# Re-timing the softmax-share joining and the scaling of the attention partials in the fused perceiver layer's unit schedule

A Trainium2 kernel in Tile, reviewed for correctness before it was run.

## The reference

~~~python
import numpy as np
import jax
import jax.numpy as jnp
def _softmax(x, axis=-1):
    return jax.nn.softmax(x, axis=axis)
def _gelu(x):
    return jax.nn.gelu(x, approximate=True)
def _silu(x):
    return jax.nn.silu(x)
def _sigmoid(x):
    return jax.nn.sigmoid(x)
def _layernorm(x, axis=-1, eps=1e-05):
    m = jnp.mean(x, axis=axis, keepdims=True)
    v = jnp.var(x, axis=axis, keepdims=True)
    return (x - m) / jnp.sqrt(v + eps)
def _scatter_add(tgt, idx, src, axis=0):
    return tgt.at[idx].add(src)
def _segment_sum(src, seg, n):
    return jax.ops.segment_sum(src, seg, n)
kernel_name = 'mk_perceiver_d1_seqx_r2_d12919'
def setup_inputs(seed: int=0):
    np.random.seed(seed)
    _w = jnp.asarray
    def _rec_inputs():
        import jax
        import jax.numpy as jnp
        _rk = jax.random.key(seed)
        x = -9.806e-05 + 1 * jax.random.normal(jax.random.fold_in(_rk, 1), (16, 128, 512), jnp.float32)
        _lenS = 128 - jax.random.randint(jax.random.fold_in(_rk, 7), (16,), 0, max(1, 128 // 4) + 1, jnp.int32)
        _lenS2 = 2048 - jax.random.randint(jax.random.fold_in(_rk, 8), (16,), 0, max(1, 2048 // 4) + 1, jnp.int32)
        _ctx_1024P = jax.random.normal(jax.random.fold_in(_rk, 11), (16, 16, 512), jnp.float32)
        _ctx_1024c = jax.random.dirichlet(jax.random.fold_in(_rk, 511), 0.3 * jnp.ones((16,), jnp.float32), (16, 2048))
        _ctx_1024t = jnp.einsum('bsk,bkd->bsd', _ctx_1024c, _ctx_1024P)
        _ctx_1024t = _ctx_1024t * jax.lax.rsqrt(jnp.mean(jnp.square(_ctx_1024t)) + 1e-12) * 0.953939
        ctx_1024 = -1.52775e-05 + 0.999936 * (_ctx_1024t + 0.3 * jax.random.normal(jax.random.fold_in(_rk, 611), (16, 2048, 512), jnp.float32))
        return (x, ctx_1024)
    x, ctx_1024 = _rec_inputs()
    def _L0_xattn_setup():
        import jax, jax.numpy as jnp
        import numpy as np
        D_MODEL = 512
        N_HEADS = 16
        HEAD_DIM = D_MODEL // N_HEADS
        key = jax.random.key(seed)
        ks = jax.random.split(key, 10)
        B, NQ, S = (8, 64, 2048)
        inv = 1.0 / np.sqrt(D_MODEL)
        inp = {'queries': jax.random.normal(ks[0], (B, NQ, D_MODEL), dtype=jnp.float32), 'context': jax.random.normal(ks[1], (B, S, D_MODEL), dtype=jnp.float32), 'wq': jax.random.normal(ks[2], (D_MODEL, D_MODEL), dtype=jnp.float32) * inv, 'bq': jnp.zeros((D_MODEL,), dtype=jnp.float32), 'wk': jax.random.normal(ks[3], (D_MODEL, D_MODEL), dtype=jnp.float32) * inv, 'bk': jnp.zeros((D_MODEL,), dtype=jnp.float32), 'wv': jax.random.normal(ks[4], (D_MODEL, D_MODEL), dtype=jnp.float32) * inv, 'bv': jnp.zeros((D_MODEL,), dtype=jnp.float32), 'wo': jax.random.normal(ks[5], (D_MODEL, D_MODEL), dtype=jnp.float32) * inv, 'bo': jnp.zeros((D_MODEL,), dtype=jnp.float32)}
        return inp
    _L0_xattn_all = _L0_xattn_setup()
    _L0_xattn_in = {k: v for k, v in _L0_xattn_all.items() if k in ('wq', 'bq', 'wk', 'bk', 'wv', 'bv', 'wo', 'bo')}
    del _L0_xattn_all
    def _L0_attn_setup():
        import jax, jax.numpy as jnp
        import numpy as np
        B_, L_, DM, DS, DFF = (2, 512, 512, 16, 2048)
        DI = 2 * DM
        DTR = (DM + 15) // 16
        K = 4
        def _rmsnorm(x, w, eps=1e-06):
            return x * jax.lax.rsqrt(jnp.mean(x * x, axis=-1, keepdims=True) + eps) * w
        def _causal_dw_conv(x, w, b):
            xp = jnp.pad(x, ((0, 0), (K - 1, 0), (0, 0)))
            out = jax.lax.conv_general_dilated(xp.transpose(0, 2, 1), w[:, None, :], window_strides=(1,), padding='VALID', dimension_numbers=('NCL', 'OIL', 'NCL'), feature_group_count=x.shape[-1])
            return out.transpose(0, 2, 1) + b
        def _mamba(Z, in_proj_w, conv_w, conv_b, x_proj_w, dt_proj_w, dt_proj_b, A_log, D, out_proj_w):
            xz = jnp.einsum('bld,ed->ble', Z, in_proj_w)
            x, z = jnp.split(xz, 2, axis=-1)
            x = jax.nn.silu(_causal_dw_conv(x, conv_w, conv_b))
            x_dbl = jnp.einsum('bld,ed->ble', x, x_proj_w)
            dt, Bm, Cm = jnp.split(x_dbl, [DTR, DTR + DS], axis=-1)
            dt = jax.nn.softplus(jnp.einsum('blr,dr->bld', dt, dt_proj_w) + dt_proj_b)
            A = -jnp.exp(A_log)
            deltaA = jnp.exp(dt[..., None] * A)
            deltaBx = dt[..., None] * Bm[:, :, None, :] * x[..., None]
            def step(h, xs):
                dA, dBx, C = xs
                h = dA * h + dBx
                y = jnp.einsum('bdn,bn->bd', h, C)
                return (h, y)
            h0 = jnp.zeros((Z.shape[0], DI, DS), Z.dtype)
            xs = (deltaA.transpose(1, 0, 2, 3), deltaBx.transpose(1, 0, 2, 3), Cm.transpose(1, 0, 2))
            _, ys = jax.lax.scan(step, h0, xs)
            y = ys.transpose(1, 0, 2) + x * D
            y = y * jax.nn.silu(z)
            return jnp.einsum('bld,ed->ble', y, out_proj_w)
        key = jax.random.key(seed)
        ks = jax.random.split(key, 12)
        r = lambda k, s: jax.random.normal(k, s, dtype=jnp.float32) * 0.02
        return {'Z': jax.random.normal(ks[0], (B_, L_, DM), dtype=jnp.float32), 'in_proj_w': r(ks[1], (2 * DI, DM)), 'conv_w': r(ks[2], (DI, K)), 'conv_b': jnp.zeros((DI,), jnp.float32), 'x_proj_w': r(ks[3], (DTR + 2 * DS, DI)), 'dt_proj_w': r(ks[4], (DI, DTR)), 'dt_proj_b': jax.random.uniform(ks[5], (DI,), jnp.float32, -4.0, -2.0), 'A_log': jnp.log(jnp.tile(jnp.arange(1, DS + 1, dtype=jnp.float32), (DI, 1))), 'D': jnp.ones((DI,), jnp.float32), 'out_proj_w': r(ks[6], (DM, DI)), 'mlp_w1': r(ks[7], (DFF, DM)), 'mlp_b1': jnp.zeros((DFF,), jnp.float32), 'mlp_w2': r(ks[8], (DM, DFF)), 'mlp_b2': jnp.zeros((DM,), jnp.float32), 'norm1_w': jnp.ones((DM,), jnp.float32)}
    _L0_attn_all = _L0_attn_setup()
    _L0_attn_in = {k: v for k, v in _L0_attn_all.items() if k in ('in_proj_w', 'conv_w', 'conv_b', 'x_proj_w', 'dt_proj_w', 'dt_proj_b', 'A_log', 'D', 'out_proj_w', 'mlp_w1', 'mlp_b1', 'mlp_w2', 'mlp_b2', 'norm1_w')}
    del _L0_attn_all
    def _L0_ffn_setup():
        import jax, jax.numpy as jnp
        import numpy as np
        E = 8
        K = 2
        D = 512
        B, N = (4, 2048)
        DC = 256
        key = jax.random.key(seed)
        ks = jax.random.split(key, 6)
        x = jax.random.normal(ks[0], (B, N, D), jnp.float32)
        cond = jax.random.normal(ks[1], (B, N, DC), jnp.float32)
        mask = jnp.ones((B, N), jnp.float32)
        W_shared = jax.random.normal(ks[2], (D, D), jnp.float32) * 0.02
        W_expert = jax.random.normal(ks[3], (D, D), jnp.float32) * 0.02
        W_gate = jax.random.normal(ks[4], (D, E - 1), jnp.float32) * 0.02
        bias = jnp.zeros((D,), jnp.float32)
        return dict(x=x, cond=cond, mask=mask, W_shared=W_shared, W_expert=W_expert, W_gate=W_gate, bias=bias)
    _L0_ffn_all = _L0_ffn_setup()
    _L0_ffn_in = {k: v for k, v in _L0_ffn_all.items() if k in ('cond', 'mask', 'W_shared', 'W_expert', 'W_gate', 'bias')}
    del _L0_ffn_all
    return {'x': x, 'ctx_1024': ctx_1024, 'L0_xattn_wq': _L0_xattn_in['wq'], 'L0_xattn_bq': _L0_xattn_in['bq'], 'L0_xattn_wk': _L0_xattn_in['wk'], 'L0_xattn_bk': _L0_xattn_in['bk'], 'L0_xattn_wv': _L0_xattn_in['wv'], 'L0_xattn_bv': _L0_xattn_in['bv'], 'L0_xattn_wo': _L0_xattn_in['wo'], 'L0_xattn_bo': _L0_xattn_in['bo'], 'L0_attn_in_proj_w': _L0_attn_in['in_proj_w'], 'L0_attn_conv_w': _L0_attn_in['conv_w'], 'L0_attn_conv_b': _L0_attn_in['conv_b'], 'L0_attn_x_proj_w': _L0_attn_in['x_proj_w'], 'L0_attn_dt_proj_w': _L0_attn_in['dt_proj_w'], 'L0_attn_dt_proj_b': _L0_attn_in['dt_proj_b'], 'L0_attn_A_log': _L0_attn_in['A_log'], 'L0_attn_D': _L0_attn_in['D'], 'L0_attn_out_proj_w': _L0_attn_in['out_proj_w'], 'L0_attn_mlp_w1': _L0_attn_in['mlp_w1'], 'L0_attn_mlp_b1': _L0_attn_in['mlp_b1'], 'L0_attn_mlp_w2': _L0_attn_in['mlp_w2'], 'L0_attn_mlp_b2': _L0_attn_in['mlp_b2'], 'L0_attn_norm1_w': _L0_attn_in['norm1_w'], 'L0_ffn_cond': _L0_ffn_in['cond'], 'L0_ffn_mask': _L0_ffn_in['mask'], 'L0_ffn_W_shared': _L0_ffn_in['W_shared'], 'L0_ffn_W_expert': _L0_ffn_in['W_expert'], 'L0_ffn_W_gate': _L0_ffn_in['W_gate'], 'L0_ffn_bias': _L0_ffn_in['bias']}
def reference(x, ctx_1024, L0_xattn_wq, L0_xattn_bq, L0_xattn_wk, L0_xattn_bk, L0_xattn_wv, L0_xattn_bv, L0_xattn_wo, L0_xattn_bo, L0_attn_in_proj_w, L0_attn_conv_w, L0_attn_conv_b, L0_attn_x_proj_w, L0_attn_dt_proj_w, L0_attn_dt_proj_b, L0_attn_A_log, L0_attn_D, L0_attn_out_proj_w, L0_attn_mlp_w1, L0_attn_mlp_b1, L0_attn_mlp_w2, L0_attn_mlp_b2, L0_attn_norm1_w, L0_ffn_cond, L0_ffn_mask, L0_ffn_W_shared, L0_ffn_W_expert, L0_ffn_W_gate, L0_ffn_bias):
    import jax
    import jax.numpy as jnp
    def _L0_xattn_ref(queries, context, wq, bq, wk, bk, wv, bv, wo, bo):
        import jax, jax.numpy as jnp
        import numpy as np
        D_MODEL = 512
        N_HEADS = 16
        HEAD_DIM = D_MODEL // N_HEADS
        B, NQ, D = queries.shape
        S = context.shape[1]
        H, HD = (N_HEADS, HEAD_DIM)
        scale = HD ** (-0.5)
        q = queries @ wq.T + bq
        k = context @ wk.T + bk
        v = context @ wv.T + bv
        q = q.reshape(B, NQ, H, HD).transpose(0, 2, 1, 3)
        k = k.reshape(B, S, H, HD).transpose(0, 2, 1, 3)
        v = v.reshape(B, S, H, HD).transpose(0, 2, 1, 3)
        attn = jnp.einsum('bhnd,bhsd->bhns', q, k) * scale
        attn = jax.nn.softmax(attn, axis=-1)
        out = jnp.einsum('bhns,bhsd->bhnd', attn, v)
        out = out.transpose(0, 2, 1, 3).reshape(B, NQ, D)
        return out @ wo.T + bo
    def _L0_attn_ref(Z, in_proj_w, conv_w, conv_b, x_proj_w, dt_proj_w, dt_proj_b, A_log, D, out_proj_w, mlp_w1, mlp_b1, mlp_w2, mlp_b2, norm1_w):
        import jax, jax.numpy as jnp
        import numpy as np
        B_, L_, DM, DS, DFF = (2, 512, 512, 16, 2048)
        DI = 2 * DM
        DTR = (DM + 15) // 16
        K = 4
        def _rmsnorm(x, w, eps=1e-06):
            return x * jax.lax.rsqrt(jnp.mean(x * x, axis=-1, keepdims=True) + eps) * w
        def _causal_dw_conv(x, w, b):
            xp = jnp.pad(x, ((0, 0), (K - 1, 0), (0, 0)))
            out = jax.lax.conv_general_dilated(xp.transpose(0, 2, 1), w[:, None, :], window_strides=(1,), padding='VALID', dimension_numbers=('NCL', 'OIL', 'NCL'), feature_group_count=x.shape[-1])
            return out.transpose(0, 2, 1) + b
        def _mamba(Z, in_proj_w, conv_w, conv_b, x_proj_w, dt_proj_w, dt_proj_b, A_log, D, out_proj_w):
            xz = jnp.einsum('bld,ed->ble', Z, in_proj_w)
            x, z = jnp.split(xz, 2, axis=-1)
            x = jax.nn.silu(_causal_dw_conv(x, conv_w, conv_b))
            x_dbl = jnp.einsum('bld,ed->ble', x, x_proj_w)
            dt, Bm, Cm = jnp.split(x_dbl, [DTR, DTR + DS], axis=-1)
            dt = jax.nn.softplus(jnp.einsum('blr,dr->bld', dt, dt_proj_w) + dt_proj_b)
            A = -jnp.exp(A_log)
            deltaA = jnp.exp(dt[..., None] * A)
            deltaBx = dt[..., None] * Bm[:, :, None, :] * x[..., None]
            def step(h, xs):
                dA, dBx, C = xs
                h = dA * h + dBx
                y = jnp.einsum('bdn,bn->bd', h, C)
                return (h, y)
            h0 = jnp.zeros((Z.shape[0], DI, DS), Z.dtype)
            xs = (deltaA.transpose(1, 0, 2, 3), deltaBx.transpose(1, 0, 2, 3), Cm.transpose(1, 0, 2))
            _, ys = jax.lax.scan(step, h0, xs)
            y = ys.transpose(1, 0, 2) + x * D
            y = y * jax.nn.silu(z)
            return jnp.einsum('bld,ed->ble', y, out_proj_w)
        y = _mamba(Z, in_proj_w, conv_w, conv_b, x_proj_w, dt_proj_w, dt_proj_b, A_log, D, out_proj_w)
        Z_mam = _rmsnorm(y + Z, norm1_w)
        h = jax.nn.gelu(jnp.einsum('bld,fd->blf', Z_mam, mlp_w1) + mlp_b1, approximate=False)
        mlp = jnp.einsum('blf,df->bld', h, mlp_w2) + mlp_b2
        return _rmsnorm(mlp + Z_mam, norm1_w)
    def _L0_ffn_ref(x, cond, mask, W_shared, W_expert, W_gate, bias):
        import jax, jax.numpy as jnp
        import numpy as np
        E = 8
        K = 2
        D = 512
        B, N = (4, 2048)
        DC = 256
        b, n, d = x.shape
        T = b * n
        xf = x.reshape(T, d)
        scores = jax.nn.softmax(xf @ W_gate, axis=-1)
        expert_weights, _ = jax.lax.top_k(scores, K)
        expert_weights = expert_weights / expert_weights.sum(-1, keepdims=True)
        expert_indices = (jnp.arange(T * K) % E).reshape(T, K)
        te = expert_indices.reshape(-1)
        w = expert_weights.reshape(-1)
        capacity = K * T // E
        order = jnp.argsort(te, stable=True)
        sorted_e = te[order]
        hist = jnp.bincount(te, length=E)
        starts = jnp.concatenate([jnp.zeros((1,), hist.dtype), jnp.cumsum(hist)[:-1]])
        pos = jnp.arange(T * K) - starts[sorted_e]
        valid = pos < capacity
        dest = jnp.where(valid, sorted_e * capacity + pos, E * capacity)
        tok = order // K
        gathered = jnp.zeros((E * capacity + 1, d), x.dtype).at[dest].set(xf[tok])
        gathered = gathered[:-1]
        y = gathered @ W_expert.T
        contrib = w[order][:, None] * y[jnp.minimum(dest, E * capacity - 1)]
        moe_out = jnp.zeros((T, d), x.dtype).at[tok].add(jnp.where(valid[:, None], contrib, 0.0))
        shared = xf @ W_shared.T
        out = (shared + moe_out + bias).reshape(b, n, d)
        return out
    x = x + _L0_xattn_ref(_layernorm(x, axis=-1), ctx_1024, L0_xattn_wq, L0_xattn_bq, L0_xattn_wk, L0_xattn_bk, L0_xattn_wv, L0_xattn_bv, L0_xattn_wo, L0_xattn_bo)
    x = x + _L0_attn_ref(_layernorm(x, axis=-1), L0_attn_in_proj_w, L0_attn_conv_w, L0_attn_conv_b, L0_attn_x_proj_w, L0_attn_dt_proj_w, L0_attn_dt_proj_b, L0_attn_A_log, L0_attn_D, L0_attn_out_proj_w, L0_attn_mlp_w1, L0_attn_mlp_b1, L0_attn_mlp_w2, L0_attn_mlp_b2, L0_attn_norm1_w)
    x = x + _L0_ffn_ref(_layernorm(x, axis=-1), L0_ffn_cond, L0_ffn_mask, L0_ffn_W_shared, L0_ffn_W_expert, L0_ffn_W_gate, L0_ffn_bias)
    return x
_drawn_inputs = setup_inputs
def setup_inputs(seed=0):
    import zlib
    import numpy as np
    out = dict(_drawn_inputs(seed))
    spreads = {'L0_xattn_bq': (0.0, 0.451),
     'L0_xattn_bk': (0.0, 0.8),
     'L0_xattn_bv': (0.0, 0.1),
     'L0_xattn_bo': (0.0, 0.1),
     'L0_attn_conv_b': (0.0, 0.8),
     'L0_attn_D': (1.0, 0.6),
     'L0_attn_mlp_b1': (0.0, 0.357),
     'L0_attn_mlp_b2': (0.0, 0.1),
     'L0_attn_norm1_w': (1.0, 0.2),
     'L0_ffn_bias': (0.0, 0.1)}
    factors = {'L0_attn_in_proj_w': 8.0,
     'L0_attn_conv_w': 8.0,
     'L0_attn_x_proj_w': 8.0,
     'L0_attn_dt_proj_w': 8.0,
     'L0_attn_dt_proj_b': 8.0,
     'L0_attn_A_log': 8.0,
     'L0_attn_out_proj_w': 8.0,
     'L0_ffn_W_gate': 8.0}
    for name, (base, spread) in spreads.items():
        noise = np.random.default_rng([zlib.crc32(name.encode()), seed]).standard_normal(out[name].shape)
        drawn = base * np.exp(spread * noise) if base else spread * noise
        out[name] = jnp.asarray(drawn.astype(out[name].dtype))
    for name, factor in factors.items():
        out[name] = (out[name] * factor).astype(out[name].dtype)
    return out
~~~

## The kernel before

This version deadlocked:

~~~text
DeadlockException: Deadlock detected!
Tile c11_7_2098 (needed by I-2099, InstDMACopy from kernel.py::117) is waiting for a slot of tag 'c11' of pool 'att' (bufs=2); all of that tag's slots are held by c11_5_1429, c11_6_1755.
Tile avs1_0_2019 (needed by I-2020, InstTensorCopy from kernel.py::289) is waiting for a slot of tag 'avs' of pool 'keep' (bufs=4); all of that tag's slots are held by avs0_0_673, avs0_1_993, avs0_2_1345, avs0_3_1684.
If the tiles on a line above must be live at the same time, raise bufs= for their tag or give some of them another tag.
  line 1130, in kernel: with tile.TileContext(nc) as tc:
~~~

Parts that the change does not touch are left out, as marked.

~~~python
from contextlib import ExitStack
import concourse.bass as bass
import concourse.tile as tile
from concourse import mybir
from concourse._compat import with_exitstack
from concourse.masks import make_identity
FP = mybir.dt.float32
AF = mybir.ActivationFunctionType
ALU = mybir.AluOpType
AX = mybir.AxisListType
PSUM = bass.MemoryType.PSUM
DRAM = bass.MemoryType.DRAM
P = 128
B, NQ, D, S = 16, 128, 512, 2048
H, HD = 16, 32
KC = D // P
SB = S // 512
DI, DS, DTR = 1024, 16, 32
EC = DI // P
DFF = 2048
FC = DFF // P
GB = 2
GT = GB * NQ
WS = 6
MB = 2
MT = MB * NQ
NE = 7
NH = 4
@with_exitstack
def perceiver_layer(ctx: ExitStack, tc: tile.TileContext, a: dict, out: bass.AP):
    nc = tc.nc
    const = ctx.enter_context(tc.tile_pool(name="const", bufs=1))
    dram = ctx.enter_context(tc.tile_pool(name="dram", bufs=1, space=DRAM))
    ident = const.tile([P, P], FP, tag="ident", name="ident")
    make_identity(nc, ident)
    def const_in(name, shape):
        t = const.tile(shape, FP, tag=name, name=name)
        nc.gpsimd.dma_start(t, a[name])
        return t
    def row_in(pool, name):
        t = pool.tile([P, D], FP, tag=name, name=name)
        nc.gpsimd.dma_start(t, a[name].partition_broadcast(P))
        return t
    x1d = dram.tile([B, NQ, D], FP, tag="x1d", name="x1d")
    zd = [dram.tile([NQ, D], FP, tag=f"zd{b}", name=f"zd{b}") for b in range(B)]
    xnd = [dram.tile([NQ, D], FP, tag=f"xnd{b}", name=f"xnd{b}") for b in range(B)]
    bcd = [dram.tile([2 * DS, GT], FP, tag=f"bcd{g}", name=f"bcd{g}") for g in range(B // GB)]
    mv = const.tile([P, B, 2], FP, tag="mv", name="mv")
    rstd = const.tile([P, B], FP, tag="rstd", name="rstd")
    mvz = const.tile([P, B, 2], FP, tag="mvz", name="mvz")
    def moments(pool, dst, src):
        st = pool.tile([P, 6], FP, tag="st", name="st", bufs=4)
# ... lines 53 to 58 left out
    def root_first(pool, src, eps):
        n = src.shape[1]
        v, y, t = (pool.tile([P, MB], FP, tag=k, name=k)[:, 0:n] for k in ("rv", "ry", "rt"))
# ... lines 62 to 76 left out
    NG = B // GB
    NU = B * SB * 4
    LAG = 22
    Z_GATES = (20, 22, 25, 34, 36, 38, 40, 50)
    NF = B // MB
    with ExitStack() as es:
        acon = es.enter_context(tc.tile_pool(name="acon", bufs=1))
        keep = es.enter_context(tc.tile_pool(name="keep", bufs=2))
        ssm = es.enter_context(tc.tile_pool(name="ssm", bufs=2))
        psum = es.enter_context(tc.tile_pool(name="psum", bufs=1, space=PSUM))
        att = es.enter_context(ExitStack())
        pool = att.enter_context(tc.tile_pool(name="att", bufs=2))
        es.enter_context(tc.manual_schedule())
        def acon_in(name, shape, src=None):
            t = acon.tile(shape, FP, tag=name, name=name)
            nc.gpsimd.dma_start(t, a[name] if src is None else src)
            return t
        banks = [psum.tile([P, 512], FP, tag=f"s{j}", name=f"bank{j}") for j in range(4)]
        avp = psum.tile([P, 4, P], FP, tag="av", name="avp")
        hst = psum.tile([P, NH // 2, GT], FP, tag="h0", name="hst")
        pa = psum.tile([P, 2, 256], FP, tag="pa", name="pa")
        pc = psum.tile([P, 2, 256], FP, tag="pc", name="pc")
# ... lines 99 to 110 left out
        def load_ctx(g, names=("c00", "c10", "c11", "c01")):
            for n in names:
                j, c = int(n[1]), int(n[2])
                t = pool.tile(
# ... lines 115 to 123 left out
        def load_w(i, b):
            for c in range(KC):
                t = ssm.tile([P, KC, P], FP, tag="ws", name=f"wqo{i}_{b}_{c}", bufs=WS)
# ... lines 127 to 131 left out
        def load_x(b):
            t = keep.tile([P, D], FP, tag="x", name=f"x{b}", bufs=4)
            nc.sync.dma_start(t, a["x"][b])
            xts[b] = t
        def reload_x(b):
            t = keep.tile([P, D], FP, tag="x", name=f"xn{b}", bufs=4)
# ... lines 138 to 141 left out
        FACTORS = {
# ... lines 143 to 150 left out
        def load_factors(of, i):
            for o, j, name in ((0, 0, "a11"), (0, 1, "a12"), (1, 1, "a22"), (1, 0, "s3")):
                t = pool.tile([P, 2, 256], FP, tag=of + name, name=of + name, bufs=1)
# ... lines 154 to 157 left out
        def weight_sums(of):
            a11, a12, a22, s3 = (wfac[of, n] for n in ("a11", "a12", "a22", "s3"))
            for n in ("s1", "s2", "s4"):
                wfac[of, n] = pool.tile([P, 2, 256], FP, tag=of + n, name=of + n, bufs=1)
# ... lines 162 to 166 left out
        def ctx_sums(g, names):
            b11, b12, b21, b22 = (ctx_t[g, j, c] for j in range(2) for c in range(2))
            for n in names:
                t = pool.tile([P, 2, 256], FP, tag=n, name=f"{n}_{g}", bufs=1)
# ... lines 171 to 192 left out
        def k_sum(g, o, c, pc, x):
            for r in range(2):
                hg = 2 * o + r
                if (g, hg) not in kts:
                    kts[g, hg] = pool.tile(
# ... lines 198 to 206 left out
        def v_sum(g, o, c, pc, x):
            t = pool.tile([P, 2, 256], FP, tag=f"v{o}{c}", name=f"v{g}_{o}{c}", bufs=1)
# ... lines 209 to 217 left out
        def hold(key, g, pa, tag):
            t = pool.tile([P, 2, 256], FP, tag=tag, name=f"{tag}{key}{g}", bufs=1)
# ... lines 220 to 232 left out
        def scores(u):
            b, sb, hg = split(u)
            for j in range(4):
                rows = slice(j * HD, (j + 1) * HD)
# ... lines 237 to 240 left out
        def maxima(u):
            b, sb, hg = split(u)
            for j in range(4):
                nc.vector.tensor_reduce(
                    stats[b][0][j][:, sb, hg : hg + 1], banks[j], AX.X, ALU.max, negate=True
                )
        def exps(u):
            b, sb, hg = split(u)
            nm, sm = stats[b]
            pr = pool.tile([P, 4, 512], FP, tag="pr", name=f"pr{u}", bufs=1)
            for j in range(4):
                h = hg * 4 + j
                nc.scalar.activation(
                    pr[:, j, :],
                    banks[j],
                    AF.Exp,
                    bias=nm[j][:, sb, hg : hg + 1],
                    accum_out=sm[:, sb, h : h + 1],
                )
            prs[u] = pr
        def turn(u, i, bank):
# ... lines 262 to 264 left out
            pT = pool.tile([P, 4, P], FP, tag="pT", name="pT", bufs=4)
# ... lines 266 to 270 left out
        def weighted(u):
            b, sb, hg = split(u)
            for i in range(4):
                for j in range(4):
# ... lines 275 to 286 left out
            if hg == 3:
                t = keep.tile([P, 4, P], FP, tag="avs", name=f"avs{b}_{sb}", bufs=4)
                nc.scalar.copy(t, avp)
                avs[b, sb] = t
        def moments_of(b):
            moments(keep, mv[:, b, :], xts[b])
# ... lines 293 to 295 left out
        def normal(b):
            x = xts[b]
            root_third(rstd[:, b : b + 1], *xts.pop((b, "r")))
            xn = keep.tile([P, D], FP, tag="aT", name="xn", bufs=1)
# ... lines 300 to 304 left out
            nm = [keep.tile([P, SB, 4], FP, tag=f"nm{j}", name=f"nm{b}_{j}") for j in range(4)]
            sm = keep.tile([P, SB, H], FP, tag="sm", name=f"sm{b}")
            stats[b] = nm, sm
        def turned(b, ps):
# ... lines 309 to 311 left out
            xnT = keep.tile([P, KC, P], FP, tag="fx", name="xnT")
            nc.vector.tensor_copy(xnT, heads(ps))
            xts[b, "t"] = xnT
        def queries(b, ps):
# ... lines 316 to 326 left out
            qT = pool.tile([P, KC, P], FP, tag="qT", name=f"qT{b}")
# ... lines 328 to 336 left out
        def joined(b):
            parts, sm = stats[b]
            nm = keep.tile([P, SB, H], FP, tag="nm", name=f"nm{b}")
# ... lines 340 to 344 left out
        def joined_first(b):
            nm, sm = stats[b]
            lo = keep.tile([P, 1, H], FP, tag="lo", name="lo")
# ... lines 348 to 351 left out
        def shares(b):
            nc.scalar.activation(stats[b][0], stats[b][0], AF.Exp)
        def joined_second(b):
            nm, sm, lo, flat = stats[b]
            nc.vector.tensor_tensor(sm, sm, nm, ALU.mult)
            nc.vector.tensor_reduce(flat, sm.rearrange("p s h -> p h s"), AX.X, ALU.add)
            nc.vector.reciprocal(lo, lo)
        def joined_third(b):
            nm, sm, lo, flat = stats[b]
            stats[b] = nm
            nc.vector.tensor_tensor(nm, nm, lo.to_broadcast([P, SB, H]), ALU.mult)
        fxs = {}
        def spread_out(b, sb):
            fx = keep.tile([P, H, HD], FP, tag="fx", name="fx")
            nc.gpsimd.tensor_copy(fx, stats[b][:, sb, :].unsqueeze(2).to_broadcast([P, H, HD]))
            fxs[b, sb] = fx.rearrange("p h d -> p (h d)")
        def scaled(b, sb, ps):
            fx = fxs.pop((b, sb))
            for hg in range(4):
                nc.tensor.transpose(heads(ps)[:, hg, :], fx[:, hg * P : (hg + 1) * P], ident)
            t = avs.pop((b, sb))
            if sb == 0:
                aT = keep.tile([P, KC, P], FP, tag="aT", name="aT", bufs=1)
# ... lines 375 to 399 left out
        def load_win(g, i):
            t = ssm.tile([P, KC, P], FP, tag="ws", name=f"win{g}_{i}", bufs=WS)
            nc.sync.dma_start(t, a["win"][i // 4][:, :, (i % 4) * P : (i % 4 + 1) * P])
            wts_in[g, i] = t
        def load_wout(g, i, ec):
            t = ssm.tile([P, KC, P], FP, tag="ws", name=f"wout{g}_{i}_{ec}", bufs=WS)
# ... lines 406 to 413 left out
        def z_turned(b, ps):
            g, i = divmod(b, GB)
            if i == 0:
                zTs[g] = ssm.tile([P, KC, GT], FP, tag="zT", name=f"zT{g}", bufs=1)
# ... lines 418 to 427 left out
        def x_part(g, ec, ps):
            ps = ps[:, 0:GT]
            in_proj(g, ec, ps)
            t = ssm.tile([P, GT], FP, tag="xa", name=f"xa{g}_{ec}", bufs=10)
# ... lines 432 to 445 left out
        def z_part(g, ec, ps):
            ps = ps[:, 0:GT]
            in_proj(g, EC + ec, ps)
            t = ssm.tile([P, GT], FP, tag="zs", name=f"zs{g}_{ec}", bufs=16)
            nc.scalar.copy(t, ps)
            zss[g, ec] = t
        def silu_first(g, ec, ts):
            v = ts[g, ec]
            t = ssm.tile([P, GT], FP, tag="sg", name="sg", bufs=4)
# ... lines 455 to 474 left out
        def load_bc(t, base):
            if 0 <= t < 32 * NG:
                g, q = t // 32, t % 4
                x = ssm.tile([P, NH, GT], FP, tag=f"bc{base}", name=f"bc{t}_{base}")
# ... lines 479 to 484 left out
        xd = ssm.tile([P, GT], FP, tag="xd", name="xd", bufs=1)
        dtw = ssm.tile([P, P], FP, tag="dtw", name="dtw", bufs=1)
# ... lines 487 to 490 left out
        def dt_first(g, ec, ps):
            ps = ps[:, 0:GT]
            nc.tensor.matmul(ps, dtw, xd, start=True, stop=True)
            e = ssm.tile([P, GT], FP, tag="e", name="e", bufs=1)
            nc.scalar.activation(e, ps, AF.Abs, bias=dtb[:, ec : ec + 1])
            nc.scalar.activation(e, e, AF.Exp, scale=-1.0)
            dt = ssm.tile([P, GT], FP, tag="dt", name="dt")
            nc.vector.tensor_scalar(dt, ps, dtb[:, ec : ec + 1], 0.0, ALU.add, ALU.max)
            u = ssm.tile([P, GT], FP, tag="u", name="u", bufs=1)
            nc.gpsimd.tensor_scalar(u, e, 1.0, 1.0, ALU.mult, ALU.add)
            dts[g, ec] = dt, e, u
        def dt_second(g, ec):
            dt, e, u = dts[g, ec]
            nc.vector.scalar_tensor_tensor(e, u, 1.0, e, ALU.subtract, ALU.subtract)
            l = ssm.tile([P, GT], FP, tag="l", name="l", bufs=1)
            nc.scalar.activation(l, u, AF.Ln)
            dts[g, ec] = dt, e, l
        def dt_third(g, ec):
# ... lines 509 to 511 left out
            dx = ssm.tile([P, GT], FP, tag="dx", name="dx")
            nc.gpsimd.tensor_tensor(dx, dt, xas[g, ec], ALU.mult)
            dts[g, ec] = dt, dx
        def inputs(g, r):
# ... lines 516 to 518 left out
            for i in range(2):
                w = ssm.tile([P, NH // 2, GT], FP, tag="w", name=f"w{i}", bufs=4)
# ... lines 521 to 545 left out
        def scan(g, r, i):
# ... lines 547 to 558 left out
            elif (q, i) == (0, 1):
                s = ssm.tile([P, 2, GT], FP, tag="ysum", name="ysum", bufs=1)
# ... lines 561 to 593 left out
        def open_ffn():
            p = es.enter_context(tc.tile_pool(name="ffn", bufs=1))
            fpool.append(p)
            def put_in(name, src, shape):
                t = p.tile(shape, FP, tag=name, name=name)
# ... lines 599 to 604 left out
        def load_rows():
            for name in ("b2", "fbias"):
                fcs[name] = fpool[0].tile([P, D], FP, tag=name, name=name)
                nc.sync.dma_start(fcs[name], a[name].partition_broadcast(P))
            for name, n in (("wg", NE), ("wsh", D)):
                fcs[name] = fpool[0].tile([P, KC, n], FP, tag=name, name=name)
                nc.sync.dma_start(fcs[name], a[name])
        def load_wex():
            fcs["wex"] = fpool[0].tile([P, KC, D], FP, tag="wex", name="wex")
# ... lines 614 to 622 left out
        def load_wf(m, k, q):
            for i in range(2):
                t = fpool[0].tile([P, 1024], FP, tag="wf", name=f"wf{m}_{k}_{q}_{i}", bufs=6)
# ... lines 626 to 632 left out
        def load_normw():
            fcs["normw"] = acon.tile([P, D], FP, tag="bo", name="normw")
            nc.sync.dma_start(fcs["normw"], a["normw"].partition_broadcast(P))
        def load_z(m):
            for i, b in seqs(m):
                assert b in done
                if m:
                    xrs[b] = fpool[0].tile([P, D], FP, tag="xr", name=f"xr{b}", bufs=6)
                else:
                    xrs[b] = keep.tile([P, D], FP, tag="x", name=f"xr{b}", bufs=4)
                nc.sync.dma_start(xrs[b], zd[b])
        def load_x1(m):
            for i, b in seqs(m):
                stage[b, "x1"] = fpool[0].tile([P, D], FP, tag="x1", name=f"x1_{b}", bufs=2)
                nc.sync.dma_start(stage[b, "x1"], x1d[b])
        def small(name, shape):
            return keep.tile(shape, FP, tag=name, name=name, bufs=2)
# ... lines 650 to 662 left out
        def x_turned(m, ii):
# ... lines 664 to 666 left out
            for i in ii:
                b = m * MB + i
                fTs[b] = fpool[0].tile([P, KC, NQ], FP, tag=f"fT{i}", name=f"fT{b}")
# ... lines 670 to 672 left out
        def turned_pair(m):
            t = fpool[0].tile([P, KC, MT], FP, tag="mT", name=f"mT{m}")
# ... lines 675 to 693 left out
        def gelus(m, q):
            ps = stage.pop((m, q))
            t = fpool[0].tile([P, 4, MT], FP, tag="hs", name=f"hs{m}_{q}", bufs=4)
# ... lines 697 to 710 left out
            order = [(j, i) for j in range(4) for i in range(MB)]
            if q == 3:
                order.sort(key=lambda ji: ji[1])
            for j, i in order:
                nc.tensor.matmul(
                    accs[m][i],
                    hss[m, q][:, j, i * NQ : (i + 1) * NQ],
                    wfs[m, 2, q, j // 2][:, j % 2, :],
                    start=(q == 0 and j == 0),
                    stop=(q == 3 and j == 3),
                )
        def with_b2(m):
            for i, b in seqs(m):
                nc.gpsimd.tensor_tensor(xrs[b], xrs[b], fcs["b2"], ALU.add)
        def mlp_sum(m, ii):
            n = len(ii)
            mv2, r, ms = small("mv2", [P, n, 2]), small("r2", [P, n]), small("ms", [P, n])
            for j, i in enumerate(ii):
                x = xrs[m * MB + i]
                nc.vector.tensor_tensor(x, x, accs[m][i], ALU.add)
                give_back(accs[m][i])
                moments(keep, mv2[:, j, :], x)
            mean_square(keep, ms, mv2)
            inv_sqrt(keep, r, ms, 1e-6)
            stage[m, *ii, "r2"] = r
        def mlp_norm(m, ii):
            n, r = len(ii), stage.pop((m, *ii, "r2"))
            mv3, r3 = small("mv3", [P, n, 2]), small("r3", [P, n])
            for j, i in enumerate(ii):
                b = m * MB + i
                x = xrs[b]
                nc.vector.scalar_tensor_tensor(
                    x, x, r[:, j : j + 1], fcs["normw"], ALU.mult, ALU.mult
                )
                nc.vector.tensor_tensor(x, x, stage.pop((b, "x1")), ALU.add)
                moments(keep, mv3[:, j, :], x)
            inv_sqrt(keep, r3, mv3[:, :, 1], 1e-5)
            stage[m, *ii, "r3"] = mv3, r3
        def flat_tile(name):
            return fpool[0].tile([P, D], FP, tag="xf", name=name, bufs=4)
        def last_norm(m, ii):
            mv3, r3 = stage.pop((m, *ii, "r3"))
            for j, i in enumerate(ii):
                b = m * MB + i
                xf = flat_tile(f"xf{b}")
                nc.vector.tensor_scalar(
                    xf, xrs[b], mv3[:, j, 0:1], r3[:, j : j + 1], ALU.subtract, ALU.mult
                )
                nc.gpsimd.tensor_tensor(xrs[b], xrs[b], fcs["fbias"], ALU.add)
                stage[b, "xf"] = xf
        def gated(m, ii):
            n, ps = len(ii), stage.pop((m, *ii, "g"))
            pg = ps[:, 0 : n * 8].rearrange("p (i e) -> p i e", e=8)[:, :, 0:NE]
            gm, gs = small("gm", [P, n, 1]), small("gs", [P, n, 1])
            sc, top = small("sc", [P, n, 8]), small("top", [P, n, 8])
            nc.vector.tensor_reduce(gm, pg, AX.X, ALU.max)
            nc.vector.memset(sc, 0.0)
            nc.vector.tensor_tensor(
                sc[:, :, 0:NE], pg, gm.to_broadcast([P, n, NE]), ALU.subtract
            )
            give_back(ps)
            nc.scalar.activation(sc[:, :, 0:NE], sc[:, :, 0:NE], AF.Exp)
            nc.vector.tensor_reduce(gs, sc[:, :, 0:NE], AX.X, ALU.add)
            nc.vector.reciprocal(gs, gs)
            nc.vector.tensor_tensor(
                sc[:, :, 0:NE], sc[:, :, 0:NE], gs.to_broadcast([P, n, NE]), ALU.mult
            )
            for j in range(n):
                nc.vector.max(top[:, j, :], sc[:, j, :])
            nc.vector.tensor_tensor(gs, top[:, :, 0:1], top[:, :, 1:2], ALU.add)
            nc.vector.reciprocal(gs, gs)
            nc.vector.tensor_tensor(
                top[:, :, 0:2], top[:, :, 0:2], gs.to_broadcast([P, n, 2]), ALU.mult
            )
            nc.vector.tensor_tensor(gs, top[:, :, 0:1], top[:, :, 1:2], ALU.add)
            for j, i in enumerate(ii):
                stage[m * MB + i, "gs"] = gs[:, j, :]
        def experts(m, ii, j):
            b = m * MB + ii[j]
            if j == 0:
                stage[m, *ii, "g"] = bank()
            pg = stage[m, *ii, "g"][:, j * 8 : j * 8 + NE]
            ps = [bank(), bank()]
            for t, w in zip(ps, ("wex", "wsh")):
                for kc in range(KC):
                    for o, x in ((t, w), (pg, "wg"))[: 2 if w == "wex" else 1]:
                        nc.tensor.matmul(
                            o,
                            fTs[b][:, kc, :],
                            fcs[x][:, kc, :],
                            start=(kc == 0),
                            stop=(kc == KC - 1),
                        )
            stage[b, "e"] = ps
        def result(m, i):
            b = m * MB + i
            pe, psh = stage[b, "e"]
            r = flat_tile(f"res{b}")
            nc.vector.tensor_tensor(r, xrs[b], psh, ALU.add)
            give_back(psh)
            stage[b, "e"] = pe, r
        def result_last(m, i):
            b = m * MB + i
            pe, r = stage.pop((b, "e"))
            nc.vector.scalar_tensor_tensor(r, pe, stage.pop((b, "gs")), r, ALU.mult, ALU.add)
            give_back(pe)
            nc.sync.dma_start(out[b], r)
        units = []
        def unit(loads=(), pe=(), post=()):
            units.append(([*loads], [*pe], [*post], []))
        def call(f, *xs):
            return lambda: f(*xs)
        def turn_unit(m, loads):
            unit(
                loads,
                [call(z_norm, m)] + [lambda i=i, b=b: turned_in(xrs[b], b, "mT") for i, b in seqs(m)],
                [call(turned_pair, m)],
            )
        both = tuple(range(MB))
        def hidden_units(m):
            for q in range(4):
                unit([call(load_wf, m, 1, q)], [call(hidden, m, q)], [call(gelus, m, q)])
            if m:
                units[-4][2].append(call(mlp_norm, m - 1, both))
                units[-3][2].append(call(last_norm, m - 1, both))
                units[-1][1].insert(0, call(x_turned, m - 1, both))
        def expert_units(m):
            for i in both:
                unit((), [call(experts, m, both, i)], [call(result, m, i)])
            units[-1][2].append(call(gated, m, both))
            units[-1][2].extend(call(result_last, m, i) for i in both)
        def second_units(m):
            for q in range(4):
                unit([call(load_wf, m, 2, q)], [call(second, m, q)])
            units[-4][3].append(call(load_x1, m))
            units[-2][2].append(call(with_b2, m))
            if m < NF - 1:
                units[-1][2].append(call(mlp_sum, m, both))
        def feed(k):
            for f in (units[k + 2][0] if k + 2 < len(units) else ()):
                f()
            for f in (units[k + 1][3] if k + 1 < len(units) else ()):
                f()
            if k:
                for f in units[k - 1][2]:
                    f()
            if k < len(units):
                for f in units[k][1]:
                    f()
        for m in range(NF - 1):
            hidden_units(m)
            if m:
                expert_units(m - 1)
            second_units(m)
            if m < NF - 2:
                units[-4][3].append(call(load_z, m + 1))
                units[-3][2].append(call(z_norm, m + 1))
                units[-2][1].extend(
                    lambda i=i, b=b: turned_in(xrs[b], b, "mT") for i, b in seqs(m + 1)
                )
                units[-2][2].append(call(turned_pair, m + 1))
        units[0][0].clear()
        units[1][0].clear()
        feeds = len(units) - 1
        m = NF - 1
        units[-1][1].append(call(z_norm, m))
        turn_unit(m, ())
        units[-1][1].pop(0)
        hidden_units(m)
        second_units(m)
        for i in both:
            units[-1][1].extend(call(f, m, (i,)) for f in (mlp_sum, mlp_norm, last_norm))
        expert_units(m - 1)
        units[-1][1].insert(0, call(x_turned, m, (0,)))
        units[-1][1].append(call(x_turned, m, (1,)))
        for i in both:
            unit(
                (),
                [call(experts, m, (i,), 0)],
                [call(f, m, x) for f, x in ((gated, (i,)), (result, i), (result_last, i))],
            )
        late, after, inner, middle, loads, head, behind = ({} for _ in range(7))
        brief = set()
        def put(where, u, f):
            where.setdefault(u, []).append(f)
        for b in range(B):
            s = 16 * b
            if b:
                put(loads, s - 9, lambda b=b: load_x(b))
                put(loads, s - 5, lambda b=b: load_w(0, b))
                put(inner, s - 8, lambda b=b: moments_of(b))
                put(middle, s - 7, lambda b=b: root_of(b))
                put(inner, s - 7, lambda b=b: normal(b))
                put(late, s - 6, lambda ps, b=b: turned(b, ps))
                put(late, s - 4, lambda ps, b=b: queries(b, ps))
            e = s + 16
            put(loads, e + 5, lambda b=b: load_w(3, b))
            put(head, e, lambda b=b: joined(b))
            put(inner, e, lambda b=b: joined_first(b))
            put(middle, e + 1, lambda b=b: shares(b))
            put(head, e + 2, lambda b=b: joined_second(b))
            put(head, e + 3, lambda b=b: joined_third(b))
            for sb in range(SB):
                put(inner, e + 3 + sb // 2, lambda b=b, sb=sb: spread_out(b, sb))
                put(late, e + 4 + sb // 2, lambda ps, b=b, sb=sb: scaled(b, sb, ps))
            put(late, e + 6, lambda ps, b=b: attended(b, ps))
            put(middle, e + 7, lambda b=b: root_of(b))
            put(inner, e + 7, lambda b=b: normed(b))
            put(late, e + 8, lambda ps, b=b: z_turned(b, ps))
            brief.add(e + 8)
        for g in range(NG):
            p = 32 * (g + 1)
            for ec in range(EC):
                put(loads, p + 8 + ec, lambda g=g, ec=ec: load_win(g, ec))
                put(loads, p + 8 + ec, lambda g=g, ec=ec: load_win(g, EC + ec))
                put(late, p + 9 + ec, lambda ps, g=g, ec=ec: x_part(g, ec, ps))
                put(late, p + 9 + ec, lambda ps, g=g, ec=ec: z_part(g, ec, ps))
                put(after, p + 10 + ec, lambda g=g, ec=ec: silu_first(g, ec, xas))
                put(after, p + Z_GATES[ec], lambda g=g, ec=ec: silu_first(g, ec, zss))
            put(late, p + 18, lambda ps, g=g: x_proj(g, ps))
            s = p + LAG
            for ec in range(EC):
                put(loads, s - 4 + 4 * ec, lambda ec=ec: load_dtproj(ec))
                put(behind, s - 3 + 4 * ec, lambda ps, g=g, ec=ec: dt_first(g, ec, ps))
                put(middle, s - 2 + 4 * ec, lambda g=g, ec=ec: dt_second(g, ec))
                put(inner, s - 2 + 4 * ec, lambda g=g, ec=ec: dt_third(g, ec))
            for i in range(GB):
                for ec in range(WS):
                    put(loads, s + 32 + 2 * i, lambda g=g, i=i, ec=ec: load_wout(g, i, ec))
                put(loads, s + 31 + 2 * i, lambda b=g * GB + i: reload_x(b))
                put(late, s + 33 + 2 * i, lambda ps, g=g, i=i: projected(g, i, ps))
        put(inner, NU - 3, lambda: anew(pc))
        put(loads, NU - 20, load_normw)
        put(loads, NU - 5, lambda: load_z(0))
        put(inner, NU - 3, lambda: z_norm(0))
        for i, b in seqs(0):
            put(late, NU - 1, lambda ps, b=b: turned_in(xrs[b], b, "mT", ps))
        load_x(0)
        load_factors("k", 1)
        load_ctx(0)
        load_factors("v", 2)
        load_w(3, -1)
        nc.scalar.preload_act_table_set("natural_log_exp_and_others")
        nc.scalar.activation(aneg, aneg, AF.Exp)
        nc.vector.tensor_scalar_mul(aneg, aneg, -1.0)
        bvx = keep.tile([P, KC, P], FP, tag="fx", name="bvx")
        nc.vector.tensor_copy(bvx, bv.unsqueeze(2).to_broadcast([P, KC, P]))
        ctx_sums(0, ("t1", "t2", "t3", "t4"))
        weight_sums("k")
        weight_sums("v")
        ways = (("k", pa, pc, "u2"), ("v", halves(banks[0]), halves(banks[1]), "u2v"))
        for ph in range(2):
            for of, sa, sc, tag in ways:
                x_products(of, 0, ph, sa, sc)
                hold(of, 0, sa, "u1")
                x_sums(of, 0, ph, sa, sc)
            for of, sa, sc, tag in ways:
                y_products(of, 0, ph, sa, sc)
                y_sums(of, 0, ph, sa, sc, tag)
        ps = banks[2]
        out_proj(bvx, -1, ps)
        nc.vector.tensor_tensor(bo, bo, ps, ALU.add)
        load_w(0, 0)
        load_ctx(1)
        moments_of(0)
        root_of(0)
        normal(0)
        turned(0, banks[3])
        queries(0, banks[2])
        anew(hst)
        last = 32 * NG + LAG + 32 + 4
        fed = 0
        for u in range(last):
            live = u < NU
            g, r = divmod(u - 32 - LAG, 32)
            scans = 0 <= g < NG
            made, phase = divmod(u + 3, 4)
            makes = 0 < made < B * SB
            of, phase = ("k", "v")[phase // 2], phase % 2
            load_bc(u + 2 - 32 - LAG, 0)
            if u % 4 == 1 and made + 1 < B * SB:
                load_ctx(made + 1, ("c00", "c10", "c11"))
            if u % 4 == 2 and made + 1 < B * SB:
                load_ctx(made + 1, ("c01",))
            for f in loads.get(u, ()):
                f()
            if scans:
                decays(g, r, 0)
            if u > NU:
                while fed < feeds * (u - NU) // (last - 1 - NU):
                    feed(fed)
                    fed += 1
            load_bc(u + 1 - 32 - LAG, DS)
            if u == NU + 1:
                load_rows()
            if live:
                scores(u)
            if 1 <= u <= NU:
                weighted(u - 1)
            if u == NU:
                att.close()
                give_back(flat(pa), banks[2], banks[1], flat(avp))
                open_ffn()
            if u == NU + 8:
                load_wex()
            for f in head.get(u, ()):
                f()
            if live:
                maxima(u)
            if makes:
                x_products(of, made, phase, pa, pc)
            if live:
                exps(u)
            if makes and u % 4 == 1:
                ctx_sums(made, ("t1", "t2"))
            if 0 <= u + 1 - 32 - LAG < 32 * NG:
                inputs(*divmod(u + 1 - 32 - LAG, 32))
            if makes and u % 4 == 1:
                ctx_sums(made, ("t3", "t4"))
            silu_third()
            if scans:
                scan(g, r, 0)
            if makes:
                hold(of, made, pa, "u1")
            if scans:
                decays(g, r, 1)
            if makes:
                x_sums(of, made, phase, pa, pc)
            after_turns = late.get(u, ())
            first = not after_turns or u in brief
            if live:
                for i in range(4 if first else 3):
                    turn(u, i, i)
            if scans:
                scan(g, r, 1)
            for f in middle.get(u, ()):
                f()
            n = len(after_turns)
            for i, f in enumerate(after_turns):
                if not live:
                    ps = bank()
                elif u % 2 and makes and i == n - 1 and u not in behind:
                    ps = flat(pc)
                else:
                    ps = banks[(3 + i + first) % 4]
                f(ps)
                if not live:
                    give_back(ps)
            if live and not first:
                turn(u, 3, (3 + n) % 4)
            for f in behind.get(u, ()):
                ps = flat(pc) if makes else banks[2] if live else bank()
                f(ps)
                if not live:
                    give_back(ps)
            for f in after.get(u, ()):
                f()
            for f in inner.get(u, ()):
                f()
            if makes:
                y_products(of, made, phase, pa, pc)
                y_sums(of, made, phase, pa, pc)
            silu_second()
        while fed < len(units):
            feed(fed)
            fed += 1
        feed(fed)
def _layout(x, ctx_1024, **w):
    import numpy as np
    def rows(m):
        return m.reshape(-1, P, m.shape[1]).transpose(1, 0, 2)
    def chan(v):
        return v.reshape(-1, P).T
    def quarters(m):
        return np.stack([rows(m[:, i * 512 : (i + 1) * 512]) for i in range(4)])
    xa = {k[len("L0_xattn_") :]: v for k, v in w.items() if k.startswith("L0_xattn_")}
    sm = {k[len("L0_attn_") :]: v for k, v in w.items() if k.startswith("L0_attn_")}
    ff = {k[len("L0_ffn_") :]: v for k, v in w.items() if k.startswith("L0_ffn_")}
    arrays = {
        "x": x,
        "ctxT": ctx_1024.reshape(B, SB, 512, KC, P).transpose(0, 1, 4, 3, 2),
        "wqkvo": np.stack([rows(xa[k].T) for k in ("wq", "wk", "wv", "wo")]),
        "bq": chan(xa["bq"]),
        "bk": chan(xa["bk"]),
        "bv": xa["bv"],
        "bo": xa["bo"],
        "win": quarters(sm["in_proj_w"].T),
        "convw": rows(sm["conv_w"]),
        "convb": chan(sm["conv_b"]),
        "xproj": rows(sm["x_proj_w"].T),
        "dtproj": sm["dt_proj_w"].T,
        "dtb": chan(sm["dt_proj_b"]),
        "alog": rows(sm["A_log"]),
        "dskip": chan(sm["D"]),
        "wout": rows(sm["out_proj_w"].T),
        "w1": quarters(sm["mlp_w1"].T),
        "b1": chan(sm["mlp_b1"]),
        "w2": rows(sm["mlp_w2"].T),
        "b2": sm["mlp_b2"],
        "normw": sm["norm1_w"],
        "wsh": rows(ff["W_shared"].T),
        "wex": rows(ff["W_expert"].T),
        "wg": rows(ff["W_gate"]),
        "fbias": ff["bias"],
    }
    return {k: np.ascontiguousarray(v) for k, v in arrays.items()}
def kernel(**inputs):
# ... lines 1118 to 1123 left out
    for name, arr in laid.items():
        arrays[f"in_{name}_dram"] = arr
        args[name] = nc.dram_tensor(
            f"in_{name}_dram", arr.shape, mybir.dt.from_np(arr.dtype), kind="ExternalInput"
        ).ap()
    out = nc.dram_tensor("out_0_dram", (B, NQ, D), FP, kind="ExternalOutput").ap()
# ... lines 1130 to 1134 left out
~~~

## The change

The layer runs as one hand-ordered schedule of units. Each batch's four attention partials (`avs`, one per context block) are weighted by their softmax shares and summed into `aT` a few trips after the batch's last unit. The change runs the share computation up to a trip earlier and spreads the four scalings over three trips, one, two and one. The first partial is then consumed one trip sooner, so the four `avs` buffers suffice for the next batch's first partial.

~~~diff
--- before.py
+++ after.py
@@ -907,13 +907,13 @@
             put(loads, e + 5, lambda b=b: load_w(3, b))
             put(head, e, lambda b=b: joined(b))
             put(inner, e, lambda b=b: joined_first(b))
             put(middle, e + 1, lambda b=b: shares(b))
-            put(head, e + 2, lambda b=b: joined_second(b))
-            put(head, e + 3, lambda b=b: joined_third(b))
+            put(inner, e + 1, lambda b=b: joined_second(b))
+            put(head, e + 2, lambda b=b: joined_third(b))
             for sb in range(SB):
-                put(inner, e + 3 + sb // 2, lambda b=b, sb=sb: spread_out(b, sb))
-                put(late, e + 4 + sb // 2, lambda ps, b=b, sb=sb: scaled(b, sb, ps))
+                put(inner, e + 2 + (sb + 1) // 2, lambda b=b, sb=sb: spread_out(b, sb))
+                put(late, e + 3 + (sb + 1) // 2, lambda ps, b=b, sb=sb: scaled(b, sb, ps))
             put(late, e + 6, lambda ps, b=b: attended(b, ps))
             put(middle, e + 7, lambda b=b: root_of(b))
             put(inner, e + 7, lambda b=b: normed(b))
             put(late, e + 8, lambda ps, b=b: z_turned(b, ps))
~~~

## The check

The check is the build for the chip, then a run in the instruction-level simulator with its race detector on. The run must end, and the outputs must be finite and agree with the reference within bounds. The ways it can end:

A. it passes
B. a data race: two accesses to the same memory (SBUF, PSUM or DRAM) that nothing orders, a PSUM bank conflict among them
C. a semaphore race: a wait that different increments can meet, or an increment or clear that is not ordered with a wait and can change what the wait sees
D. deadlock or hang: instructions wait on each other for ever, whether the build finds the cycle, the simulator stops, or the run times out
E. NaN or inf turns up in an output or on the way
F. wrong values: finite, but they differ from the reference by more than the check allows
G. a read of memory that was never written or still holds another tile's data, or an access out of bounds
H. the build refuses the kernel: no space, an operand or instruction that the hardware rules do not allow, or a check of the builder such as low-precision accumulation
I. the chip stops the program with an error

## The review, before the run

Write e = 16(b+1). `manual_schedule()` keeps code order, so the place of each call within a trip decides everything. The relevant order is loads, `weighted`, `head`, `exps`, `middle`, `late`, `behind`, `after`, `inner`.

**`avs`, 4 slots (the reported deadlock).** `weighted(u - 1)` allocates `avs{b}_{sb}` at trip 16b+4sb+4. `avs1_0` is therefore first written at trip 20, early in the trip. Before the change, `scaled(0,0)` ran in `late` of that same trip, behind the copy it had to release. Now `e + 3 + (sb + 1) // 2` gives trips 19, 20, 20, 21. `avs0_0` is released at 19, and `avs0_1` at 20 against a need at 24. `avs0_2` and `avs0_3` have more room. The pattern repeats every 16 trips.

**`c11` line of the message.** `c11_7` loads at trip 21. `c11_5` belongs to `made` 5, trips 17 to 20. Its last uses sat behind the stuck copy, so this line is a consequence and not a second cycle.

**`fx`, 2 slots.** Spreads are in `inner` at e+2, e+3, e+3, e+4. Scalings are in `late` at e+3, e+4, e+4, e+5. `late` precedes `inner`, so fx0 is released before fx1 and fx2 are written, and both are released before fx3. At most two are live. `xnT` uses the tag at e-6 to e-4 and e+10 to e+12.

**`aT`, 1 slot.** It is live from e+3 to `attended` at e+6. The `xn` that shares the tag is written at e+9, and the earlier one is finished at e-6.

**Share chain.** `joined` is in head e and `joined_first` in inner e. `shares` is in middle e+1 and `joined_second` in inner e+1, after it. `joined_third` is in head e+2, before `spread_out(0)` in inner e+2. Each tuple form of `stats[b]` exists when it is unpacked.

**PSUM in the newly occupied trip e+3.**
- At u = 19 and 35, u is odd and not in `behind`, so `scaled` takes `flat(pc)`. That is after `x_sums` and before `y_products`. `z_part` at u = 43 and 47 already uses `pc` in the same v, phase 0 slot.
- From u = 51 every u%4 == 3 trip is in `behind`, through the last `makes` trips. `scaled` takes `banks[3]`, turn 3 takes `banks[0]`, and `dt_first` takes `pc`. `projected` at p+55 already has this layout.
- At e+4 there are still two calls, in banks 3 and 0, with turn 3 in bank 1. At e+5 one call remains, in `pc`.
- No other `late` entry falls on e+3 to e+5. `x_part` covers residues 9 to 16 mod 32, and the rest are 6, 8, 10, 12, 18, 22 to 26, 28 and 31.

**Tail, b = 15.** e+3 = 259 is past NU, so `bank()` is used and returned at once. `behind` already takes a bank at 259 (p = 224, ec = 4), so one is free there. The joined tiles come from `keep`, not the closed `att` pool.

**Numerics and uninitialised reads.** The partials keep the order 0 to 3. The four transposes of `scaled` write the whole bank before it is read.

**Least trust.** Trips after 20 were never reached by the earlier build, so a tight slot count there is unproven. The tightest visible one is `x` with 4 slots at u = 87: x4, x5, x6 and xn0 are live when xn1 asks. The sync queue then waits until `projected` frees xn0 in `late` of that trip. The `bc` load issued behind it serves the scan of trip 88, so there is no cycle. `xa` peaks at about 10 of 10. The bodies of `scaled`, `attended` and `normed` are partly hidden.

A 0.84, B 0.02, C 0.01, D 0.07, E 0.01, F 0.02, G 0.01, H 0.02, I 0.00
Forecast: A

## The result

The version deadlocked.

~~~text
DeadlockException: Deadlock detected!
Tile xn1_9295 (needed by I-9296, InstDMACopy from kernel.py::138) is waiting for a slot of tag 'x' of pool 'keep' (bufs=4); all of that tag's slots are held by x4_5390, x5_7226, x6_9293, xn0_9046.
If the tiles on a line above must be live at the same time, raise bufs= for their tag or give some of them another tag.
  line 1130, in kernel: with tile.TileContext(nc) as tc:
~~~

## The repair

A later version passed the same check. Against the failing version:

~~~diff
--- before.py
+++ after.py
@@ -890,19 +890,19 @@
                 [call(f, m, x) for f, x in ((gated, (i,)), (result, i), (result_last, i))],
             )
         late, after, inner, middle, loads, head, behind = ({} for _ in range(7))
         brief = set()
         def put(where, u, f):
             where.setdefault(u, []).append(f)
         for b in range(B):
             s = 16 * b
             if b:
-                put(loads, s - 9, lambda b=b: load_x(b))
+                put(loads, s - 8, lambda b=b: load_x(b))
                 put(loads, s - 5, lambda b=b: load_w(0, b))
                 put(inner, s - 8, lambda b=b: moments_of(b))
                 put(middle, s - 7, lambda b=b: root_of(b))
                 put(inner, s - 7, lambda b=b: normal(b))
                 put(late, s - 6, lambda ps, b=b: turned(b, ps))
                 put(late, s - 4, lambda ps, b=b: queries(b, ps))
             e = s + 16
             put(loads, e + 5, lambda b=b: load_w(3, b))
             put(head, e, lambda b=b: joined(b))
~~~

## Why

**The count.** Tag `x` of pool `keep` has four slots. `load_x` and `reload_x` both draw on it.

- `put(loads, s - 9, lambda b=b: load_x(b))` with s = 16b loads x4 at trip 55, x5 at 71 and x6 at 87.
- `put(loads, s + 31 + 2 * i, lambda b=g * GB + i: reload_x(b))` uses s = 32(g + 1) + 22, which is 54 for g = 0. It loads xn0 at trip 85 and xn1 at 87.

Both requests of trip 87 are in `loads[87]`. The loop over `b` fills that list before the loop over `g`, and no other entry falls on 87. So x6 comes directly before xn1, as the tile numbers 9293 and 9295 agree. x6 takes the fourth slot and xn1 is the fifth tile.

**Who could release.** xn1 is requested first in code order. The earliest release comes later in the same trip.

- `projected(0, 0)`, at s + 33 = 87 in `late`, should be the end of xn0.
- `z_turned(4)`, at e + 8 = 88 in `late`, is the likely end of x4. The message still lists x4, and `attended(4)` was at 86.
- x5 and x6 serve batches whose `normed` is at 103 and 119.

**Why it is a cycle and not a stall.** A later release alone need not deadlock. The first message lists I-2099 as waiting although I-2020 was stuck, so queues advance separately. Here the releases must themselves need something behind xn1's DMA. Two links are likely, both in lines left out.

- Only `for ec in range(WS)`, six of EC = 8 `wout` chunks, is loaded in advance, at trip 86, into a `ws` tag of six slots. The last two must be issued later, and `projected` needs them. If their DMAs share xn1's queue, they sit behind it.
- `load_z` later reads `zd[b]`, so a finished batch must be stored there. If that store reads xn0 and uses the same queue, xn0 cannot be released until xn1's DMA has gone.

Either link holds xn0. x4 is then probably held by a store of its own behind xn1, or by in-order work after `projected`. The evidence does not settle which link closes the cycle, nor the queue of line 138. `load_x`, which is shown, uses `nc.sync`.

**The change under review** has nothing to do with this. It moves no request or release of tag `x`. It did clear the earlier deadlock: neither `avs` nor `c11` appears in the new message. The `x` fault was already in the version before, which stopped earlier, where avs1_0 is first written at trip 20.

**The repair** is one line, `put(loads, s - 8, lambda b=b: load_x(b))`. x6 now asks at trip 88.

- At 87 the holders are x4, x5, xn0 and xn1, exactly four, so xn1's DMA proceeds and whatever is queued behind it can run.
- By `loads` of 88, `projected(0, 0)` precedes x6 in code order.
- `moments_of(6)`, in `inner` of 88, still follows the load.

The same meeting would have recurred every 32 trips (x8 with xn3 at 119, up to x14 at 215). The shift removes all of them. This is a cure: the peak demand in code order falls from five to four. The load loses its one-trip lead over its reader, and no timing is shown.

## On a chip

As written the build raises the exception, so nothing reaches a chip. If the same instruction order were issued with waits for the slot, the queue holding xn1's load would wait for a release that itself needs work behind it, and the kernel would hang; the Trainium skill's "Debugging Trainium Hangs" lists unsatisfiable waits as a cause of hangs. This rests on the link in the left-out lines, and no chip run is shown.

## The review in hindsight

The review found the exact place: "x4, x5, x6 and xn0 are live when xn1 asks", at u = 87. It then dismissed it and chose A, with 0.07 on D.

The step that went wrong is "The `bc` load issued behind it serves the scan of trip 88, so there is no cycle." It checked one transfer behind xn1 and took it to be the only one that mattered. It also assumed that `projected` could finish while the sync queue stood still.

Visible code spoke against that. `for ec in range(WS)` loads six of EC = 8 `wout` chunks, and tag `ws` has six slots, so two more loads had to come after the trip-86 batch and before `projected` could end. `load_z` reading `zd[b]` also implies a store of each finished batch that it loads. With the bodies of `projected` and `reload_x` left out, a full tag whose only releases lie later in code order was an open suspicion, not a closed one.

The `avs`, `fx` and `c11` accounts fit the result, since none of those tags appears in the new message. The remark that trips after 20 "were never reached by the earlier build" was the right warning and deserved more weight.

## What to carry to other kernels

When a change clears a build deadlock, recount every tag over the trips that the earlier build never reached, since an old fault can lie there. Where two loaders share a tag, list their requests by trip and by place within the trip, and compare the peak with `bufs`. If a request precedes the release it needs, follow everything queued behind that request, loads and stores alike, before calling it a stall. Moving one request past the release can cure it without another buffer.
